# A change to a kernel

A Trainium2 kernel in raw Bass. Each change is traced through the code before it is run; then its result is given, and at the end why.

## The inputs

From the reference program:

~~~python
kernel_name = 'mk_gps_d2_gnn_r32_91c959'
~~~

The reference program's inputs, by name, type and shape:

~~~text
x: float32 [625, 256]
src: int32 [20625]
dst: int32 [20625]
edge_type_8: int32 [20625]
edge_weight1: float32 [20625, 1]
L0_gnn_basis: float32 [4, 256, 256]
L0_gnn_comp: float32 [8, 4]
L0_gnn_loop_weight: float32 [256, 256]
L0_gnn_bias_param: float32 [256]
L0_mix_Wq: float32 [256, 256]
L0_mix_bq: float32 [256]
L0_mix_Wk: float32 [256, 256]
L0_mix_bk: float32 [256]
L0_mix_Wv: float32 [256, 256]
L0_mix_bv: float32 [256]
L0_mix_Wo: float32 [256, 256]
L0_mix_bo: float32 [256]
L0_mix_W1: float32 [256, 1024]
L0_mix_b1: float32 [1024]
L0_mix_W2: float32 [1024, 256]
L0_mix_b2: float32 [256]
L0_mix_ln1_g: float32 [256]
L0_mix_ln1_b: float32 [256]
L0_mix_ln2_g: float32 [256]
L0_mix_ln2_b: float32 [256]
L0_ffn_Wr: float32 [256, 8]
L0_ffn_br: float32 [8]
L0_ffn_ln_g: float32 [8, 256]
L0_ffn_ln_b: float32 [8, 256]
L0_ffn_W1: float32 [8, 256, 1024]
L0_ffn_b1: float32 [8, 1024]
L0_ffn_W2: float32 [8, 1024, 256]
L0_ffn_b2: float32 [8, 256]
L1_gnn_W_bases: float32 [256, 128]
L1_gnn_W_comb: float32 [256, 96]
L1_gnn_b_comb: float32 [96]
L1_gnn_conv_bias: float32 [256]
L1_gnn_gn_weight: float32 [256]
L1_gnn_gn_bias: float32 [256]
L1_gnn_gn_mean_scale: float32 [256]
L1_mix_W_qk: float32 [2, 256, 256]
L1_mix_b_qk: float32 [2, 256]
L1_mix_W_v: float32 [256, 256]
L1_mix_b_v: float32 [256]
L1_mix_gamma: float32 [256]
L1_mix_beta: float32 [256]
L1_ffn_Wr: float32 [256, 64]
L1_ffn_br: float32 [64]
L1_ffn_W1: float32 [64, 256, 512]
L1_ffn_b1: float32 [64, 512]
L1_ffn_W2: float32 [64, 512, 256]
L1_ffn_b2: float32 [64, 256]
~~~

## The kernel

This version passes the check below. Parts that the changes do not touch are left out, as marked.

~~~python
from contextlib import ExitStack
import concourse.bass as bass
from concourse import mybir
F32 = mybir.dt.float32
BF16 = mybir.dt.bfloat16
I32 = mybir.dt.int32
U32 = mybir.dt.uint32
F16 = mybir.dt.float16
ALU = mybir.AluOpType
ACT = mybir.ActivationFunctionType
AX = mybir.AxisListType
N = 625
TP = 125
NT = N // TP
D = 256
KD = D // 128
NP = N + 1
HN = NP // 2
E = 20625
EP = 125
EC = E // EP
R0 = 8
NB0 = 4
DFF = 1024
E0, H0 = 8, 1024
E1, H1 = 64, 512
DB = 128
NH, NK, FH = 8, 12, 32
CAP = 64
NBLK = E0 + (2 * N - E0) // 128
NFULL = 14
SPARE = E1 * CAP
GC = 3
EG = EC // GC
WIN = 16
NW = -(-N // WIN)
NPAD = NW * WIN
KC = 3 * NB0 + 1
# ... lines 39 to 44 stand in the diff
NMB = -(-E // MB)
NDB = -(-NMB // 2)
# ... lines 47 to 55 left out
class Chain:
    def __init__(self, eng, sem):
        self.eng, self.sem, self.n, self.off = eng, sem, 0, None
    def mark(self, ins):
        self.n += 1
        ins.then_inc(self.sem, 1)
    def wait(self):
        self.eng.wait_ge(self.sem, self.n if self.off is None else self.off + self.n)
    def done(self, ins):
        self.mark(ins)
        self.wait()
    def enter(self, i, k):
        self.off, self.k, self.n0 = i * k, k, self.n
    def leave(self, count):
        assert self.n - self.n0 == self.k, (self.n - self.n0, self.k)
        self.n, self.off = self.n0 + self.k * count, None
def gps_kernel(nc, a):
    with ExitStack() as ctx:
        def sb(name, shape, dt=F32):
            return ctx.enter_context(nc.sbuf_tensor(name, shape, dt))
        def sem(name):
            return ctx.enter_context(nc.semaphore(name))
        ps = ctx.enter_context(nc.psum_tensor("ps", [128, 8, 512], F32))
        iota_f = sb("iota_f", [128, 128])
        iota16 = sb("iota16", [128, NPAD], F16)
        ident = sb("ident", [128, 128])
# ... lines 82 to 85 left out
        srcf = sb("srcf", [EP, EC])
        dstf = sb("dstf", [EP, EC])
        dstw = sb("dstw", [EP, EC])
        winlow = sb("winlow", [1, EG], I32)
        wide = sb("wide", [1, 1], I32)
        srcs = sb("srcs", [128, E // 128], I32)
        unsorted = sb("unsorted", [EP, 1])
# ... lines 93 to 112 left out
        basis = arena[:, 0:NB0 * KD * D].rearrange("p (b c d) -> p b c d", b=NB0, c=KD)
        adj5 = arena[0:TP, 6144:6144 + 5 * NT * NPAD].rearrange("p (k t n) -> p k t n", k=5, t=NT)
# ... lines 115 to 123 left out
        w1 = arena[:, 2048:2048 + KD * DFF].rearrange("p (c h) -> p c h", c=KD)
        w2 = arena[:, 2048 + KD * DFF:2048 + 2 * KD * DFF].rearrange("p (c d) -> p c d", c=DFF // 128)
        wr0 = sb("wr0", [128, KD, E0])
        wr1 = sb("wr1", [128, KD, E1])
        wbc = sb("wbc", [128, KD, DB + NH * NK])
        lwq, lwk, lwv = wq, wkv[:, :, 0:D], wkv[:, :, D:2 * D]
        x = sb("x", [TP, NT, D])
        xn = sb("xn", [TP, NT, D])
# ... lines 132 to 138 stand in the diff
        maskb = stage[:, :].bitcast(BF16)[:, 0:NT * N].rearrange("p (t n) -> p t n", t=NT)
        big = sb("big", [128, 8, NP])
        qphi = sb("qphi", [128, KD, NP])
        kphi_all = sb("kphi", [128, NT, D])
# ... lines 143 to 146 left out
        ksbd = sb("ksbd", [128, KD, 128])
        tmpf = sb("tmpf", [128, NP])
# ... lines 149 to 165 stand in the diff
        dinv = sb("dinv", [TP, NT])
        max5 = sb("max5", [128, 5])
# ... lines 168 to 178 left out
        get = sb("get", [TP, 2, NT], U32)
# ... lines 180 to 182 left out
        flat = big[:, :, :].rearrange("p a b -> p (a b)")
# ... lines 184 to 186 left out
        aflag = held_rows[0:EP, 1500:1583].bitcast(BF16)[:, 0:EC]
        srcpm = held_rows[0:EP, 1584:1584 + EC].bitcast(I32)
        dpm = held_rows[0:EP, 1752:1752 + EC].bitcast(I32)
        dnx = held_rows[0:EP, 1920:1920 + EC].bitcast(I32)
        dcmp = held_rows[0:EP, 2088:2088 + EC]
        src16 = held_rows[0:EP, 2256:2339].bitcast(F16)[:, 0:EC]
        span = held_rows[:, 2340:2344].rearrange("p (h k) -> p h k", h=2)
        glow, ghigh, gover = (held_rows[0:1, 2344 + k * EG:2344 + (k + 1) * EG] for k in range(3))
        raw128 = held_rows[:, 2512:2768].bitcast(I32).rearrange("p (h e) -> p h e", h=2)
        row128 = held_rows[:, 2768:3024].rearrange("p (h e) -> p h e", h=2)
# ... lines 197 to 203 left out
        ohs = flat[0:EP, 1296:1296 + GC * NPAD].bitcast(BF16).rearrange("p (s u n) -> p s u n", s=2, u=GC)
        weighted = flat[0:EP, 3216:3216 + GC * KC * WIN].bitcast(BF16).rearrange("p (s u k n) -> p s u k n", s=2, u=GC,
                                                                                k=KC)
# ... lines 207 to 214 stand in the diff
        arep = late[:, 1024:1792].bitcast(BF16).rearrange("p (s n) -> p s n", s=3)
        runs = late[:, 1792:2816].rearrange("p (s n) -> p s n", s=2)
# ... lines 217 to 235 left out
        zerow = zerob[:, :].bitcast(F32).unsqueeze(1)
# ... lines 237 to 252 left out
        xs = nc.dram_tensor("xs", [SPARE + 2 * N, D], F32, kind="Internal")
        fys = nc.dram_tensor("fys", [NBLK * 128, D], F32, kind="Internal")
# ... lines 255 to 258 left out
        ld_basis = sem("ld_basis")
        ld_w, ld_lw = sem("ld_w"), sem("ld_lw")
        consts_ready = sem("consts_ready")
        dchain, achain, pchain = sem("dve_step"), sem("act_step"), sem("pool_step")
        ld_lists, ld_comp, ld_qkv, ld_wo = sem("ld_lists"), sem("ld_comp"), sem("ld_qkv"), sem("ld_wo")
        types_ready, types_mm, types_out = sem("types_ready"), sem("types_mm"), sem("types_out")
# ... lines 265 to 270 stand in the diff
        wide_out = sem("wide_out")
        acc_zero, flushed, slow_step = sem("acc_zero"), sem("flushed"), sem("slow_step")
        e_oh, e_used, sums_out = sem("e_oh"), sem("e_used"), sem("sums_out")
        p_mm, p_out = sem("p_mm"), sem("p_out")
        lists_ready, lists_stored, ends_got = sem("lists_ready"), sem("lists_stored"), sem("ends_got")
# ... lines 276 to 287 left out
        tr_mm, tr_copied = sem("tr_mm"), sem("tr_copied")
        m_mm, m_out, m_pre, m_exp = sem("m_mm"), sem("m_out"), sem("m_pre"), sem("m_exp")
        m_relu = sem("m_relu")
# ... lines 291 to 305 left out
        xs_zero, put_ready, xs_put = sem("xs_zero"), sem("put_ready"), sem("xs_put")
# ... lines 307 to 320 left out
        def row(name, parts=TP):
            return rows[0:parts, ROWS.index(name), :]
# ... lines 323 to 327 left out
        n_w = 7
# ... lines 329 to 376 left out
        def _(sp):
# ... lines 378 to 417 left out
            sp.wait_ge(lists_ready, 2)
            sp.dma_start(src_list.ap().rearrange("(p c) -> p c", p=EP), src16[:, :]).then_inc(lists_stored, 16)
# ... lines 420 to 423 left out
            sp.dma_start(basis[:, :, :, :], a["L0_gnn_basis"].rearrange("b (c p) d -> p b c d", p=128)
                         ).then_inc(ld_basis, 16)
            sp.dma_start(wo[:, :, :], chunked(a["L0_mix_Wo"])).then_inc(ld_wo, 16)
# ... lines 427 to 433 stand in the diff
                             (wr1[:, :, :], chunked(a["L1_ffn_Wr"])),
                             (wbc[:, :, 0:DB], chunked(a["L1_gnn_W_bases"])),
                             (wbc[:, :, DB:], chunked(a["L1_gnn_W_comb"])),
                             (b2e1[:, :], a["L1_ffn_b2"])):
                sp.dma_start(dst, src).then_inc(ld_w, 16)
            sp.wait_ge(m_mm, 7)
# ... lines 440 to 522 left out
        def _(pool):
# ... lines 524 to 529 left out
            pool.tensor_copy(identb[:, :], ident[:, :]).then_inc(consts_ready, 1)
# ... lines 531 to 539 left out
            step.done(pool.memset(sameunit[:, :], 1.0))
            step.done(pool.affine_select(out=sameunit[:, :], in_=sameunit[:, :], compare_op=ALU.is_ge, fill=0.0,
# ... lines 542 to 548 stand in the diff
                    for t in range(NT):
                        pool.indirect_dma_start(xs.ap(), bass.IndirectOffsetOnAxis(ap=put[:, k, t:t + 1], axis=0),
                                                xn[:, t, :], None).then_inc(xs_put, 16)
# ... lines 552 to 557 left out
            pool.wait_ge(xs_zero, 16 * 5)
            dispatch(0)
            for q in range(2):
                pool.wait_ge(fy_stored[q], 16 * ((NFULL + 1 - q) // 2))
            def rest():
                for q in range(2):
                    pool.wait_ge(fy_stored[q], 16 * ((NBLK + 1 - q) // 2))
# ... lines 565 to 598 left out
        def _(pe):
# ... lines 600 to 610 left out
            def turned():
                pe.wait_ge(tr_copied, ntr[0])
# ... lines 613 to 631 left out
            pe.matmul(ps[0:EP, 3, 0:EG], ones[0:1, 0:EP], glow, start=True, stop=True).then_inc(ed_mm, 1)
            pe.wait_ge(comp_ready, 1)
            pe.wait_ge(types_out, 3)
            for q in range((NCU + 1) // 2):
                if q >= 3:
                    pe.wait_ge(coef_out, q - 2)
                for u in range(2 * q, min(2 * q + 2, NCU)):
# ... lines 639 to 649 stand in the diff
                nm[0] += 1
                m.then_inc(m_mm, 1)
            def feature_half(out, w, src, j, hf):
                for k in range(KD):
                    m = pe.matmul(out, w[:, k, j * 128:(j + 1) * 128], src[:, k, hf * HN:(hf + 1) * HN],
                                  start=(k == 0), stop=(k == KD - 1))
                return m
            def feature_major(w, src, j, b0):
# ... lines 658 to 665 stand in the diff
                    for k in range(KD):
                        m = pe.matmul(ps[0:TP, 6 + t // 2 % 2, (t % 2) * D:(t % 2 + 1) * D],
                                      xnT[:, k, t * TP:(t + 1) * TP], loopw[:, k, :], start=(k == 0),
                                      stop=(k == KD - 1))
                m.then_inc(adj_mm, 1)
            def turn_vectors():
                pe.wait_ge(ld_vec, 16 * n_vec)
                pe.wait_ge(sums_out, 2)
# ... lines 674 to 679 left out
            def queries(j):
                if j:
                    pe.wait_ge(m_out, 1)
                else:
                    turned()
                product(feature_major(wq, xnT, j, 6))
            def keys_values(t):
                pe.wait_ge(m_out, max(2, t + 1))
                for k in range(KD):
                    m = pe.matmul(ps[0:TP, 6 + t % 2, :], xnT[:, k, t * TP:(t + 1) * TP], wkv[:, k, :],
                                  start=(k == 0), stop=(k == KD - 1))
                product(m)
            def key_value_sums():
                pe.wait_ge(m_out, 7)
# ... lines 694 to 698 left out
            def attend(i):
                j, hf = i // 2, i % 2
                pe.wait_ge(m_out, 8 + i)
                pe.matmul(ps[:, 6, 0:HN], ksbd[:, j, :], qphi[:, j, hf * HN:(hf + 1) * HN], start=True, stop=True)
                product(pe.matmul(ps[:, 7, 0:HN], kvbd[:, j, :], qphi[:, j, hf * HN:(hf + 1) * HN],
                                  start=True, stop=True))
            def attended(t):
                pe.wait_ge(ld_wo, 16)
                pe.wait_ge(m_out, 12 if t < 2 else 12 + t - 1)
                for k in range(KD):
                    m = pe.matmul(ps[0:TP, 6 + t % 2, 0:D], xT2[:, k, t * TP:(t + 1) * TP], wo[:, k, :],
                                  start=(k == 0), stop=(k == KD - 1))
                product(m)
            def mixed_turn(j):
                pe.wait_ge(m_out, 17)
                pe.wait_ge(norm_ready, 2)
                turned()
                for t in range(NT):
                    m = pe.transpose(ps[:, 6 + t // 4, t % 4 * TP:(t % 4 + 1) * TP], ya[:, t, j * 128:(j + 1) * 128],
# ... lines 718 to 730 stand in the diff
            def window_sums(s, u, first):
                for t in range(NT):
                    at = s * 1536 + t * TCOL
                    m = pe.matmul(psflat[:, at:at + KC * WIN], ohs[:, s, u, t * TP:t * TP + 128],
                                  weighted[:, s, u].rearrange("p k n -> p (k n)"),
                                  start=first and t % 2 == 0, stop=False, skip_group_check=True)
                return m
            def narrow_groups():
# ... lines 739 to 750 stand in the diff
                    if w:
                        pe.wait_ge(flushed, w)
                    clear(range(3), 128)
                    with pe.Fori(0, EG) as i:
                        pe.wait_ge(e_oh, i + (w * EG + 1))
# ... lines 756 to 764 stand in the diff
                wide_groups()
                pe.nop()
            with pe.Else():
# ... lines 768 to 821 stand in the diff
                    for k in range(KD):
# ... lines 823 to 1158 left out
        def _(act):
            def sqrt_of(dst, src, count):
                act.wait_ge(var_ready, count)
                nc.scalar.activation(dst, src, ACT.Sqrt).then_inc(rstd_ready, 1)
            act.sem_inc(moe_act, 2)
# ... lines 1164 to 1170 left out
            for q in range((NCU + 1) // 2):
                act.wait_ge(coef_mm, q + 1)
# ... lines 1173 to 1209 stand in the diff
            def gates():
                moe["r"] += 1
# ... lines 1212 to 1227 left out
            def load_block(s, c):
                n_ = no(s, c, 0)
                act.dma_start(fx[:, c % 2, :], xs.ap()[bass.ds(n_ * 128, 128), :]).then_inc(fx_loaded[c % 2], 16)
# ... lines 1231 to 1324 left out
        def _(dve):
            v = nc.vector
            step = Chain(dve, dchain)
            done, mark = step.done, step.mark
            def mark_free(ins):
                ins.then_inc(mx_agg, 1)
# ... lines 1331 to 1336 stand in the diff
            ntr = [0]
            def turn(dst, b0=0):
# ... lines 1339 to 1351 left out
            def layernorm(dst, src, last=True):
                for t in range(NT):
                    mark(v.bn_stats(stats[:, t, :], src[:, t, :]))
                step.wait()
# ... lines 1356 to 1370 left out
            def all_tiles(name):
                return row(name).unsqueeze(1).to_broadcast([TP, NT, D])
            def affine(dst, g, b):
                done(tt(dst[:, :, :], dst[:, :, :], all_tiles(g), ALU.mult))
                return tt(dst[:, :, :], dst[:, :, :], all_tiles(b), ALU.add)
# ... lines 1376 to 1401 left out
            tt(compblk[:, :, :], compk[:, :].unsqueeze(1).to_broadcast([CU * R0, CU, KC]),
               sameunit[:, :].unsqueeze(2).to_broadcast([CU * R0, CU, KC]), ALU.mult).then_inc(comp_ready, 1)
            dve.wait_ge(ed_mm, 1)
            tt(types[:, :, :], ps[0:EP, 1, 0:EC].unsqueeze(2).to_broadcast([EP, EC, R0]),
               iota_f[0:EP, 0:R0].unsqueeze(1).to_broadcast([EP, EC, R0]), ALU.is_equal).then_inc(types_ready, 1)
# ... lines 1407 to 1410 left out
            done(v.tensor_reduce(ghigh, ps[0:1, 2, 256:256 + EC].rearrange("p (g u) -> p g u", u=GC), AX.X,
                                 ALU.max))
            dve.wait_ge(ed_low, 1)
# ... lines 1414 to 1440 stand in the diff
            def add_last(bank):
                return tt(x[:, 4, :], x[:, 4, :], ps[0:TP, bank, 0:D], ALU.add)
            def add_loop(part):
                dve.wait_ge(adj_mm, part + 1)
                (add_last(6) if part else add_four(6)).then_inc(sums_out, 1)
            def keep_vectors():
# ... lines 1447 to 1451 left out
                step.wait()
                dve.wait_ge(tr_copied, ntr[0])
                dve.wait_ge(sums_out, 2)
                done(tt(x[:, :, :], x[:, :, :], row("gbias").unsqueeze(1).to_broadcast([TP, NT, D]), ALU.add))
                mark(v.memset(vext[:, :, :, 128:129], 1.0))
            def queries(j):
                dve.wait_ge(m_mm, j + 1)
# ... lines 1459 to 1491 left out
            def attend(i):
                j, hf = i // 2, i % 2
                dve.wait_ge(m_mm, 9 + i)
                t3 = tmpf[:, hf * HN:(hf + 1) * HN]
                done(v.tensor_scalar(t3, ps[:, 6, 0:HN], 1e-6, None, ALU.add))
                done(v.reciprocal(t3, t3))
                tt(xT2[:, j, hf * HN:(hf + 1) * HN], ps[:, 7, 0:HN], t3, ALU.mult).then_inc(m_out, 1)
                dve.wait_ge(m_out, 9 + i)
            def attended(t):
                dve.wait_ge(m_mm, 13 + t)
                done(tt(ya[:, t, :], ps[0:TP, 6 + t % 2, 0:D], row("bo"), ALU.add))
                tt(ya[:, t, :], ya[:, t, :], xn[:, t, :], ALU.add).then_inc(m_out, 1)
            def first_norm():
                dve.wait_ge(m_out, 17)
                layernorm(ya, ya, last=False)
                affine(ya, "ln1_g", "ln1_b").then_inc(norm_ready, 1)
                nnorm[0] += 1
                dve.wait_ge(norm_ready, nnorm[0])
            def mixed_turn(j):
                ntr[0] += 1
# ... lines 1512 to 1526 stand in the diff
            def weigh_window(chain, s, cols):
                chain.done(tt(ohw[:, s], iota_f[0:EP, 0:WIN].unsqueeze(1).to_broadcast([EP, GC, WIN]),
                              cols.unsqueeze(2).to_broadcast([EP, GC, WIN]), ALU.is_equal))
            def spread_window(s, at):
                return tt(weighted[:, s], ohw[:, s].unsqueeze(2).to_broadcast([EP, GC, KC, WIN]),
                          coef[:, at, :].unsqueeze(3).to_broadcast([EP, GC, KC, WIN]), ALU.mult)
            def one_hot(s, u, col):
# ... lines 1534 to 1567 stand in the diff
                sums = psflat[0:TP, 0:NT * TCOL].rearrange("p (t n) -> p t n", t=NT)
                for w in range(NW):
                    wide_step.done(v.tensor_scalar(dstw[:, :], dstf[:, :], float(w * WIN), None, ALU.subtract))
                    with dve.Fori(0, EG) as i:
                        wide_step.enter(i, 1)
                        dve.wait_ge(e_used, i + (w * EG + 1))
                        at = bass.ds(i * GC, GC)
# ... lines 1575 to 1577 left out
                        spread_window(0, at).then_inc(e_oh, 1)
                        wide_step.leave(EG)
                    dve.wait_ge(e_used, (w + 1) * EG + 1)
                    win = slice(w * WIN, (w + 1) * WIN)
                    v.tensor_copy(adj5[:, 0:5, :, win], rows_of(sums, 0, 5)).then_inc(slow_flush, 1)
# ... lines 1583 to 1585 left out
                    dve.wait_ge(slow_flush, 3 * w + 2)
                    tt(adj5[:, 0:4, :, win], adj5[:, 0:4, :, win], rows_of(sums, 9, 13), ALU.add
# ... lines 1588 to 1620 stand in the diff
                dve.wait_ge(r_mm, r0 + 1)
                step.done(tt(lg[:, :, 0:ne], ps[0:TP, 6, 0:NT * ne].rearrange("p (t e) -> p t e", t=NT),
                             rb[0:TP, :].unsqueeze(1).to_broadcast([TP, NT, ne]), ALU.add))
                for k in range(2):
# ... lines 1625 to 1627 left out
                    step.wait()
                    for t in range(NT):
                        mark(v.max_index(i8[:, t, :], m8[:, t, :], cur[:, t, 0:ne]))
                    step.wait()
# ... lines 1632 to 1765 left out
            def one_hot(i):
                d = PE_DB[i]
                n = min(2 * MB, E - d * 2 * MB)
                dve.wait_ge(srep_loaded[i % 2], 16 * (i // 2 + 1))
                if i >= 2:
                    dve.wait_ge(msg_mm, min(2 * PE_DB[i - 2] + 2, NMB))
                for t in range(NT):
                    m = v.tensor_scalar(onehot[:, i % 2, t, 0:n], srep[:, i % 2, 0:n], nodeid[:, t:t + 1], None,
                                        ALU.is_equal)
                m.then_inc(onehot_ready, 1)
# ... lines 1776 to 1825 left out
            def queries():
                for j in range(KD):
                    dve.wait_ge(l_mm, j + 1)
                    c = VCOL["bqk"] + j
                    v.tensor_scalar(qphi[:, j, :].rearrange("p (b n) -> p b n", b=2), ps[:, 2 * j:2 * j + 2, 0:HN],
                                    vecs[:, c:c + 1], None, ALU.add).then_inc(l_out, 1)
# ... lines 1832 to 2052 left out
~~~

## The check

Each version is built for the chip and then run in the instruction-level simulator with its race detector on. The run must end, and the outputs must be finite and agree with the reference within bounds. A version can fail by a data race, a semaphore race, a deadlock, NaN or inf, wrong values, a read of memory that it has not written, or a refusal by the build. The simulator fills memory that was never written with NaN and refuses most reads of bytes that still belong to an earlier tile.

## Change 1, to the kernel above

~~~diff
--- before.py
+++ after.py
@@ -39,6 +39,8 @@
 CU = 15
 NCU = EC // CU
 TCOL = 256
+PARTS = ((0, 2), (2, 4), (4, 5))
+READY = (26, 48)
 ROWCH = (128, EC - 128)
 BIG = 2.0 ** 120
 MB = 512
@@ -132,7 +134,8 @@
         xnT = sb("xnT", [128, KD, NP])
         xT2 = sb("xT2", [128, KD, NP])
         ya = sb("ya", [TP, NT, D])
-        yb = sb("yb", [TP, NT, D])
+        yb_all = sb("yb", [128, NT, D])
+        yb = yb_all[0:TP]
         stats = sb("stats", [TP, NT, 6])
         mv = sb("mv", [TP, NT, 2])
         rstd = sb("rstd", [TP, NT])
@@ -149,17 +152,18 @@
         scr = sb("scr", [128, NP])
         tmpg = scr
         tmpr = scr[0:TP, 0:2 * D]
-        lg = sb("lg", [TP, NT, E1])
-        lg2 = sb("lg2", [TP, NT, E1])
-        m8 = sb("m8", [TP, NT, 8])
-        i8 = sb("i8", [TP, NT, 8], U32)
-        i8f = sb("i8f", [TP, NT, 8])
+        picks = sb("picks", [TP, 3 * NT * E1 + 3 * NT * 8])
+        lg, lg2, comb = (picks[:, k * NT * E1:(k + 1) * NT * E1].rearrange("p (t e) -> p t e", t=NT)
+                         for k in range(3))
+        m8, i8, i8f = (picks[:, 3 * NT * E1 + k * NT * 8:3 * NT * E1 + (k + 1) * NT * 8].rearrange(
+            "p (t e) -> p t e", t=NT) for k in range(3))
+        i8 = i8.bitcast(U32)
         gate = sb("gate", [TP, NT, 4])
-        comb = sb("comb", [TP, NT, E1])
-        combT = sb("combT", [128, N])
+        weights = sb("weights", [128, NT * NH * NK + N + 1])
+        combT = weights[:, NT * NH * NK:NT * NH * NK + N]
         bas = yb
         basT = combT
-        wgt = sb("wgt", [TP, NT, NH * NK])
+        wgt = weights[0:TP, 0:NT * NH * NK].rearrange("p (t k) -> p t k", t=NT)
         agg = big[0:TP, :, :].rearrange("p a b -> p (a b)")[:, 0:NT * 3 * DB].rearrange("p (t n) -> p t n", t=NT)
         aggmT = xT2[:, 0, 0:N]
         deg = sb("deg", [TP, NT])
@@ -207,8 +211,11 @@
         ohw = flat[0:EP, 3840:3840 + GC * WIN].bitcast(BF16).rearrange("p (s u n) -> p s u n", s=2, u=GC)
         coef = flat[0:EP, 3888:3888 + 1073].bitcast(BF16)[:, 0:EC * KC].rearrange("p (c k) -> p c k", k=KC)
         psflat = ps[:, :, :].rearrange("p b n -> p (b n)")
-        gT = [qphi[:, :, :], kphi_all[:, :, :].rearrange("p t d -> p (t d)")[:, 0:KD * NP].rearrange(
-            "p (c n) -> p c n", c=KD)]
+        sums_kept = [region[0:EP, 0:NT * KC * WIN].rearrange("p (t n) -> p t n", t=NT) for region in (picks, weights)]
+        gT = [region[:, 0:KD * 2 * TP].rearrange("p (c n) -> p c n", c=KD) for region in (tmpf, scr)]
+        hid = [region[:, j * NP:(j + 1) * NP] for region in (
+            qphi[:, :, :].rearrange("p c n -> p (c n)"), kphi_all[:, :, :].rearrange("p t d -> p (t d)"),
+            yb_all[:, :, :].rearrange("p t d -> p (t d)"), flat) for j in range(KD)]
         onehot = stage[:, :].bitcast(BF16).rearrange("p (s t n) -> p s t n", s=2, t=NT)
         late = shared[:, 8192:8192 + 4096]
         srep = late[0:TP, 0:1024].bitcast(F16).rearrange("p (s n) -> p s n", s=2)
@@ -265,6 +272,7 @@
         coef_mm, coef_out, comp_ready, unit_mask = (sem("coef_mm"), sem("coef_out"), sem("comp_ready"),
                                                     sem("unit_mask"))
         row_ready, row_mm = sem("row_ready"), sem("row_mm")
+        sums_out2, p_added = sem("sums_out2"), sem("p_added")
         flush_step, slow_flush = sem("flush_step"), sem("slow_flush")
         g_mm, g_out, g_used = sem("g_mm"), sem("g_out"), sem("g_used")
         edges_ready, ed_mm, ed_low, ed_out = sem("edges_ready"), sem("ed_mm"), sem("ed_low"), sem("ed_out")
@@ -427,7 +435,7 @@
             sp.wait_ge(lists_stored, 48)
             sp.wait_ge(row_mm, 1)
             sp.wait_ge(coef_out, 6)
-            sp.wait_ge(wide_out, 1)
+            sp.wait_ge(wide_out, 2)
             for dst, src in ((w1[:, :, :], chunked(a["L0_mix_W1"])),
                              (w2[:, :, :], chunked(a["L0_mix_W2"])),
                              (wr0[:, :, :], chunked(a["L0_ffn_Wr"])),
@@ -542,7 +550,32 @@
                                          base=0, pattern=[[-R0, CU]], channel_multiplier=1))
             pool.affine_select(out=sameunit[:, :], in_=sameunit[:, :], compare_op=ALU.is_ge, fill=0.0, base=R0 - 1,
                                pattern=[[R0, CU]], channel_multiplier=-1).then_inc(unit_mask, 1)
-            pool.memset(adj5[:, :, :, :], 0.0).then_inc(acc_zero, 1)
+            pool.memset(adj5[:, 3:5, :, :], 0.0).then_inc(acc_zero, 1)
+            def rows_of(g, k0, k1):
+                return sums_kept[g % 2][:, :, k0 * WIN:k1 * WIN].rearrange("p t (k n) -> p k t n", n=WIN)
+            def add_sums(g):
+                low = pool.value_load(winlow[0:1, g:g + 1], min_val=0, max_val=N - 1)
+                win = bass.ds(low, WIN)
+                pool.wait_ge(sums_out2, g + 1)
+                if g:
+                    pool.wait_ge(flushed, g)
+                pool.tensor_tensor(adj5[:, 0:5, :, win], adj5[:, 0:5, :, win], rows_of(g, 0, 5), ALU.add
+                                   ).then_inc(flush_step, 1)
+                pool.wait_ge(flush_step, 2 * g + 1)
+                pool.tensor_tensor(adj5[:, 0:4, :, win], adj5[:, 0:4, :, win], rows_of(g, 5, 9), ALU.add
+                                   ).then_inc(flush_step, 1)
+                pool.wait_ge(flush_step, 2 * g + 2)
+                pool.tensor_tensor(adj5[:, 0:4, :, win], adj5[:, 0:4, :, win], rows_of(g, 9, 13), ALU.add
+                                   ).then_inc(flushed, 1)
+            pool.wait_ge(ed_out, 2)
+            pool.wait_ge(acc_zero, 2)
+            spread = pool.value_load(wide[0:1, 0:1], min_val=0, max_val=E)
+            with pool.If(spread < 1):
+                for g in range(EG):
+                    add_sums(g)
+                pool.nop()
+            with pool.Else():
+                pool.nop()
             def dispatch(n):
                 pool.wait_ge(put_ready, n + 1)
                 for k in range(2):
@@ -639,11 +672,6 @@
                     m = pe.matmul(ps[0:EP, 5 + q % 3, (u % 2) * CU * KC:(u % 2 + 1) * CU * KC], typesT[:, u, :],
                                   compblk[:, :, :].rearrange("p c k -> p (c k)"), start=True, stop=True)
                 m.then_inc(coef_mm, 1)
-            pe.wait_ge(row_ready, 1)
-            pe.wait_ge(coef_out, 6)
-            for h, n in ((0, 128), (1, 32)):
-                m = pe.transpose(ps[:, 5, h * 128:h * 128 + n], row128[0:n, h, :], ident[0:n, 0:n])
-            m.then_inc(row_mm, 1)
             pe.wait_ge(ed_out, 2)
             nm = [0]
             def product(m):
@@ -658,8 +686,15 @@
                 for hf in range(2):
                     m = feature_half(ps[:, b0 + hf, 0:HN], w, src, j, hf)
                 return m
+            def list_rows():
+                pe.wait_ge(row_ready, 1)
+                pe.wait_ge(coef_out, 6)
+                for h, n in ((0, 128), (1, 32)):
+                    m = pe.transpose(ps[:, 6, h * 128:h * 128 + n], row128[0:n, h, :], ident[0:n, 0:n])
+                m.then_inc(row_mm, 1)
             def loop_product(part):
                 pe.wait_ge(ld_qkv, 64)
+                pe.wait_ge(wide_out, 2)
                 if part:
                     pe.wait_ge(sums_out, 1)
                 for t in (range(4), (4,))[part]:
@@ -718,13 +753,65 @@
                                      ident[0:TP, 0:TP])
                 m.then_inc(tr_mm, 1)
                 ntr[0] += 1
-            between = {1: [lambda: loop_product(0)], 2: [lambda: loop_product(1)], 4: [turn_vectors], 6: [lambda: queries(0)], 8: [lambda: queries(1)],
-                       11: [lambda: keys_values(0)], 13: [lambda: keys_values(1)], 15: [lambda: keys_values(2)],
-                       17: [lambda: keys_values(3)], 19: [lambda: keys_values(4)], 22: [key_value_sums],
-                       25: [lambda: attend(0)], 27: [lambda: attend(1)], 29: [lambda: attend(2)],
-                       31: [lambda: attend(3)], 34: [lambda: attended(0)], 35: [lambda: attended(1)],
-                       36: [lambda: attended(2)], 37: [lambda: attended(3)], 38: [lambda: attended(4)],
-                       48: [lambda: mixed_turn(0)], 50: [lambda: mixed_turn(1)]}
+            def hidden_half(i):
+                if i == 0:
+                    turned()
+                    pe.wait_ge(ld_w, 16 * n_w)
+                if i >= 2:
+                    pe.wait_ge(m_relu, i - 1)
+                product(feature_half(ps[:, 6 + i % 2, 0:HN], w1, xT2, i // 2, i % 2))
+            def mixed(t):
+                pe.wait_ge(m_relu, 16)
+                if t >= 2:
+                    pe.wait_ge(m_out, 17 + t - 1)
+                for k in range(8):
+                    m = pe.matmul(ps[0:TP, 6 + t % 2, 0:D], hid[k][:, t * TP:(t + 1) * TP], w2[:, k, :],
+                                  start=(k == 0), stop=(k == 7))
+                product(m)
+            def aggregate(part, b, c):
+                i = part * 8 + b * KD + c
+                t0, t1 = PARTS[part]
+                if i % 8 == 0:
+                    pe.wait_ge(flushed, READY[part] if part < 2 else EG)
+                    pe.wait_ge(ld_basis, 16)
+                    pe.wait_ge(m_out, 17 if part == 0 else 22)
+                if i:
+                    pe.wait_ge(g_out, i)
+                for s in range(NT):
+                    m = pe.matmul(ps[:, 6, 0:(t1 - t0) * TP], xn[:, s, c * 128:(c + 1) * 128],
+                                  adj5[:, b, s, t0 * TP:t1 * TP], start=(s == 0), stop=(s == NT - 1))
+                m.then_inc(g_mm, 1)
+            def project(part, b):
+                t0, t1 = PARTS[part]
+                pe.wait_ge(g_out, part * 8 + KD * (b + 1))
+                if b == 0 and part:
+                    pe.wait_ge(p_added, part)
+                for t in range(t0, t1):
+                    for c in range(KD):
+                        m = pe.matmul(ps[0:TP, 7, (t - t0) * D:(t - t0 + 1) * D],
+                                      gT[b % 2][:, c, (t - t0) * TP:(t - t0 + 1) * TP], basis[:, b, c, :],
+                                      start=(b == 0 and c == 0 and t == t0), stop=False, skip_group_check=True)
+                m.then_inc(g_used, 1)
+            def part_steps(part):
+                steps = []
+                for b in range(NB0):
+                    for c in range(KD):
+                        steps.append(lambda b=b, c=c: aggregate(part, b, c))
+                        if b and c == 0:
+                            steps.append(lambda b=b: project(part, b - 1))
+                steps.append(lambda: project(part, NB0 - 1))
+                return steps
+            order = [(0, list_rows), (1, lambda: loop_product(0)), (2, lambda: loop_product(1)), (3, turn_vectors),
+                     (4, lambda: queries(0)), (6, lambda: queries(1))]
+            order += [(7 + t, lambda t=t: keys_values(t)) for t in range(NT)]
+            order += [(13, key_value_sums)]
+            order += [(15 + i, lambda i=i: attend(i)) for i in range(4)]
+            order += [(19 + t, lambda t=t: attended(t)) for t in range(NT)]
+            order += [(READY[0] + 1 + i // 2, f) for i, f in enumerate(part_steps(0))]
+            order += [(35, lambda: mixed_turn(0)), (36, lambda: mixed_turn(1))]
+            order += [(37 + i // 3, lambda i=i: hidden_half(i)) for i in range(16)]
+            order += [(43 + t, lambda t=t: mixed(t)) for t in range(NT)]
+            order += [(READY[1] + 1 + i // 2, f) for i, f in enumerate(part_steps(1))]
             def clear(banks, parts):
                 for b in banks:
                     pe.matmul(ps[0:parts, b, :], zerob[:, 0:parts], zerob[:, :], start=True, stop=True)
@@ -739,12 +826,13 @@
                 for g in range(EG):
                     pe.wait_ge(e_oh, g + 1)
                     if g >= 2:
-                        pe.wait_ge(flushed, g - 1)
+                        pe.wait_ge(sums_out2, g - 1)
                     for u in range(GC):
                         m = window_sums(g % 2, u, u == 0)
                     m.then_inc(e_used, 1)
-                    for piece in between.get(g, ()):
-                        piece()
+                    for at, piece in order:
+                        if at == g:
+                            piece()
             def wide_groups():
                 pe.sem_inc(e_used, 1)
                 for w in range(NW):
@@ -756,9 +844,9 @@
                         for u in range(GC):
                             m = window_sums(0, u, False)
                         m.then_inc(e_used, 1)
-                for g in sorted(between):
-                    for piece in between[g]:
-                        piece()
+                pe.sem_inc(flushed, EG - NW)
+                for at, piece in order:
+                    piece()
             spread = pe.value_load(wide[0:1, 0:1], min_val=0, max_val=E)
             counts = ntr[0], nm[0]
             with pe.If(spread > 0):
@@ -768,54 +856,8 @@
                 ntr[0], nm[0] = counts
                 narrow_groups()
                 pe.nop()
-            def hidden_half(i):
-                if i >= 3:
-                    pe.wait_ge(m_relu, i - 2)
-                product(feature_half(ps[:, 5 + i % 3, 0:HN], w1, xT2, i // 2, i % 2))
-            def mixed(t):
-                pe.wait_ge(m_relu, 16)
-                if t >= 3:
-                    pe.wait_ge(m_out, 17 + t - 2)
-                for k in range(8):
-                    m = pe.matmul(ps[0:TP, 5 + t % 3, 0:D], big[:, k, t * TP:(t + 1) * TP], w2[:, k, :],
-                                  start=(k == 0), stop=(k == 7))
-                product(m)
-            def aggregate(i):
-                b, c, hf = i // 4, i // 2 % 2, i % 2
-                if i >= 2:
-                    pe.wait_ge(g_out, i - 1)
-                for s in range(NT):
-                    m = pe.matmul(ps[:, 3 + i % 2, 0:HN], xn[:, s, c * 128:(c + 1) * 128],
-                                  adj5[:, b, s, hf * HN:(hf + 1) * HN], start=(s == 0), stop=(s == NT - 1))
-                m.then_inc(g_mm, 1)
-            def project(b):
-                pe.wait_ge(g_out, 4 * b + 4)
-                for t in range(NT):
-                    for c in range(KD):
-                        m = pe.matmul(ps[0:TP, t // 2, (t % 2) * D:(t % 2 + 1) * D], gT[b % 2][:, c, t * TP:(t + 1) * TP],
-                                      basis[:, b, c, :], start=(b == 0 and c == 0 and t % 2 == 0), stop=False,
-                                      skip_group_check=True)
-                m.then_inc(g_used, 1)
-            turned()
-            pe.wait_ge(ld_w, 16 * n_w)
-            pe.wait_ge(sums_out, 3)
-            pe.wait_ge(ld_basis, 16)
-            for i in range(16):
-                hidden_half(i)
-                if i % 4 == 3:
-                    aggregate(i // 4)
-            for i in range(4, 8):
-                aggregate(i)
-            for t in range(NT):
-                mixed(t)
-            project(0)
-            for i in range(8, 12):
-                aggregate(i)
-            project(1)
-            for i in range(12, 16):
-                aggregate(i)
-            project(2)
-            project(3)
+            for step in part_steps(2):
+                step()
             moe = dict(h=0, y=0, r=0)
             def router(ne, w_r, b2, logits_src):
                 for t in range(NT):
@@ -1173,37 +1215,63 @@
                 n = min(2, NCU - 2 * q) * CU
                 nc.scalar.copy(coef[:, 2 * q * CU:2 * q * CU + n, :].rearrange("p c k -> p (c k)"),
                                ps[0:EP, 5 + q % 3, 0:n * KC]).then_inc(coef_out, 1)
-            for j in range(KD):
+            def query_exp(j):
                 act.wait_ge(m_pre, j + 1)
                 nc.scalar.activation((tmpf, tmpg)[j][:, :], (tmpf, tmpg)[j][:, :], ACT.Exp).then_inc(m_exp, 1)
-            for q in range(4):
-                act.dma_start(xs.ap()[0:SPARE, :].rearrange("(q p r) d -> q p r d", q=4, p=128)[q],
-                              zerow.to_broadcast([128, SPARE // 512, D])).then_inc(xs_zero, 16)
-            act.dma_start(fys.ap()[NFULL * 128:NBLK * 128, :].rearrange("(p r) d -> p r d", p=128),
-                          zerow.to_broadcast([128, NBLK - NFULL, D])).then_inc(xs_zero, 16)
-            for t in range(NT):
+            def zero_rows():
+                for q in range(4):
+                    act.dma_start(xs.ap()[0:SPARE, :].rearrange("(q p r) d -> q p r d", q=4, p=128)[q],
+                                  zerow.to_broadcast([128, SPARE // 512, D])).then_inc(xs_zero, 16)
+                act.dma_start(fys.ap()[NFULL * 128:NBLK * 128, :].rearrange("(p r) d -> p r d", p=128),
+                              zerow.to_broadcast([128, NBLK - NFULL, D])).then_inc(xs_zero, 16)
+            def key_exp0(t):
                 act.wait_ge(m_pre, 3 + t)
                 nc.scalar.activation(tmpr[:, (t % 2) * D:(t % 2 + 1) * D], tmpr[:, (t % 2) * D:(t % 2 + 1) * D],
                                      ACT.Exp).then_inc(m_exp, 1)
-            sqrt_of(rstd[:, :], rstd[:, :], 2)
-            def keep_aggregate(i):
-                b, c, hf = i // 4, i // 2 % 2, i % 2
-                act.wait_ge(g_mm, i + 1)
-                if b >= 2 and i % 4 == 0:
-                    act.wait_ge(g_used, b - 1)
-                nc.scalar.copy(gT[b % 2][:, c, hf * HN:(hf + 1) * HN], ps[:, 3 + i % 2, 0:HN]).then_inc(g_out, 1)
-            for i in range(16):
+            def keep_hidden_half(i):
                 act.wait_ge(m_mm, 18 + i)
                 c = VCOL["b1"] + i // 2
-                nc.scalar.activation(big[:, i // 2, i % 2 * HN:(i % 2 + 1) * HN], ps[:, 5 + i % 3, 0:HN], ACT.Relu,
+                nc.scalar.activation(hid[i // 2][:, i % 2 * HN:(i % 2 + 1) * HN], ps[:, 6 + i % 2, 0:HN], ACT.Relu,
                                      bias=vecs[:, c:c + 1]).then_inc(m_relu, 1)
-                if i % 4 == 3:
-                    keep_aggregate(i // 4)
-            for i in range(4, 12):
-                keep_aggregate(i)
-            sqrt_of(rstd[:, :], rstd[:, :], 3)
-            for i in range(12, 16):
-                keep_aggregate(i)
+            def keep_aggregate(part, b, c):
+                act.wait_ge(g_mm, part * 8 + b * KD + c + 1)
+                if c == 0 and part * NB0 + b >= 2:
+                    act.wait_ge(g_used, part * NB0 + b - 1)
+                n = (PARTS[part][1] - PARTS[part][0]) * TP
+                nc.scalar.copy(gT[b % 2][:, c, 0:n], ps[:, 6, 0:n]).then_inc(g_out, 1)
+            def kept_part(part):
+                return [lambda b=b, c=c: keep_aggregate(part, b, c) for b in range(NB0) for c in range(KD)]
+            def keep_sums(g):
+                act.wait_ge(e_used, g + 1)
+                if g >= 2:
+                    act.wait_ge(flushed, g - 1)
+                at = g % 2 * 1536
+                nc.scalar.copy(sums_kept[g % 2],
+                               psflat[0:TP, at:at + NT * TCOL].rearrange("p (t n) -> p t n", t=NT)[:, :, 0:KC * WIN]
+                               ).then_inc(sums_out2, 1)
+            order = [(4, lambda: query_exp(0)), (6, lambda: query_exp(1))]
+            order += [(7 + t, lambda t=t: key_exp0(t)) for t in range(NT)]
+            order += [(13, zero_rows), (25, lambda: sqrt_of(rstd[:, :], rstd[:, :], 2))]
+            agg_at = [i for i in range(12) if i not in (3, 6, 9, 11)]
+            order += [(READY[0] + 1 + agg_at[i] // 2, f) for i, f in enumerate(kept_part(0))]
+            order += [(37 + i // 3, lambda i=i: keep_hidden_half(i)) for i in range(16)]
+            order += [(48, lambda: sqrt_of(rstd[:, :], rstd[:, :], 3))]
+            order += [(READY[1] + 1 + agg_at[i] // 2, f) for i, f in enumerate(kept_part(1))]
+            act.wait_ge(ed_out, 2)
+            spread = act.value_load(wide[0:1, 0:1], min_val=0, max_val=E)
+            with act.If(spread < 1):
+                for g in range(EG):
+                    keep_sums(g)
+                    for at, piece in order:
+                        if at == g:
+                            piece()
+                act.nop()
+            with act.Else():
+                for at, piece in order:
+                    piece()
+                act.nop()
+            for step in kept_part(2):
+                step()
             for n in (4, 5):
                 sqrt_of(rstd[:, :], rstd[:, :], n)
             moe = dict(r=0)
@@ -1331,6 +1399,7 @@
             def tt(out, p, q, op):
                 return v.tensor_tensor(out, p, q, op)
             v.memset(zerob[:, :], 0.0).then_inc(consts_ready, 1)
+            v.memset(adj5[:, 0:3, :, :], 0.0).then_inc(acc_zero, 1)
             for dst in (xnT, xT2, qphi):
                 mark(v.memset(dst[:, :, N:NP], 0.0))
             step.wait()
@@ -1414,27 +1483,33 @@
             done(tt(ghigh, ghigh, glow, ALU.subtract))
             mark(v.tensor_copy(winlow[:, :], glow))
             done(v.tensor_scalar(gover, ghigh, float(WIN), None, ALU.is_ge))
+            for part in range(2):
+                done(v.tensor_scalar(ghigh[:, READY[part]:EG], glow[:, READY[part]:EG], float(PARTS[part][1] * TP), None,
+                                     ALU.is_lt))
+                done(tt(gover[:, READY[part]:EG], gover[:, READY[part]:EG], ghigh[:, READY[part]:EG], ALU.max))
             v.tensor_reduce(wide[:, :], gover, AX.X, ALU.max).then_inc(ed_out, 1)
             dve.wait_ge(ed_mm, 2)
             tt(dstw[:, :].rearrange("p (g u) -> p g u", u=GC),
                dstf[:, :].rearrange("p (g u) -> p g u", u=GC),
                ps[0:EP, 3, 0:EG].unsqueeze(2).to_broadcast([EP, EG, GC]), ALU.subtract).then_inc(ed_out, 1)
             dve.wait_ge(ed_out, 2)
-            dve.wait_ge(ld_lists, 96)
-            mark(v.tensor_copy(src16[:, :], srcpm))
-            mark(v.tensor_copy(row128[:, 0, :], raw128[:, 0, :]))
-            v.tensor_copy(row128[0:32, 1, :], raw128[0:32, 1, :]).then_inc(row_ready, 1)
-            done(v.memset(dcmp[:, :], 0.0))
-            mark(tt(dcmp[0:EP, 0:EC - 1], dpm[:, 0:EC - 1], dnx[:, 0:EC - 1], ALU.not_equal))
-            done(tt(dcmp[0:EP - 1, EC - 1:EC], dpm[0:EP - 1, EC - 1:EC], dnx[0:EP - 1, EC - 1:EC], ALU.not_equal))
-            v.tensor_scalar(aflag[:, :], dcmp[:, :], -BIG, None, ALU.mult).then_inc(lists_ready, 2)
-            dve.wait_ge(lists_ready, 2)
-            done(v.memset(dcmp[:, :], 0.0))
-            mark(tt(dcmp[0:EP, 0:EC - 1], dpm[:, 0:EC - 1], dnx[:, 0:EC - 1], ALU.is_gt))
-            done(tt(dcmp[0:EP - 1, EC - 1:EC], dpm[0:EP - 1, EC - 1:EC], dnx[0:EP - 1, EC - 1:EC], ALU.is_gt))
-            v.tensor_reduce(unsorted[:, :], dcmp[:, :], AX.X, ALU.add).then_inc(wide_out, 1)
-            dve.wait_ge(row_mm, 1)
-            mark(v.tensor_copy(srcs[:, 0:160], ps[:, 5, 0:160]))
+            def edge_lists():
+                dve.wait_ge(ld_lists, 96)
+                mark(v.tensor_copy(src16[:, :], srcpm))
+                mark(v.tensor_copy(row128[:, 0, :], raw128[:, 0, :]))
+                v.tensor_copy(row128[0:32, 1, :], raw128[0:32, 1, :]).then_inc(row_ready, 1)
+                done(v.memset(dcmp[:, :], 0.0))
+                mark(tt(dcmp[0:EP, 0:EC - 1], dpm[:, 0:EC - 1], dnx[:, 0:EC - 1], ALU.not_equal))
+                done(tt(dcmp[0:EP - 1, EC - 1:EC], dpm[0:EP - 1, EC - 1:EC], dnx[0:EP - 1, EC - 1:EC], ALU.not_equal))
+                v.tensor_scalar(aflag[:, :], dcmp[:, :], -BIG, None, ALU.mult).then_inc(lists_ready, 2)
+                dve.wait_ge(lists_ready, 2)
+                done(v.memset(dcmp[:, :], 0.0))
+                mark(tt(dcmp[0:EP, 0:EC - 1], dpm[:, 0:EC - 1], dnx[:, 0:EC - 1], ALU.is_gt))
+                done(tt(dcmp[0:EP - 1, EC - 1:EC], dpm[0:EP - 1, EC - 1:EC], dnx[0:EP - 1, EC - 1:EC], ALU.is_gt))
+                v.tensor_reduce(unsorted[:, :], dcmp[:, :], AX.X, ALU.add).then_inc(wide_out, 1)
+            def keep_rows_list():
+                dve.wait_ge(row_mm, 1)
+                v.tensor_copy(srcs[:, 0:160], ps[:, 6, 0:160]).then_inc(wide_out, 1)
             def add_four(b0):
                 return tt(x[:, 0:4, :], x[:, 0:4, :], ps[0:TP, b0:b0 + 2, :].rearrange("p b (t d) -> p (b t) d", t=2),
                           ALU.add)
@@ -1512,15 +1587,34 @@
                 dve.wait_ge(tr_mm, ntr[0])
                 mark(v.tensor_copy(xT2[:, j, 0:4 * TP], ps[:, 6, 0:4 * TP]))
                 v.tensor_copy(xT2[:, j, 4 * TP:N], ps[:, 7, 0:TP]).then_inc(tr_copied, 1)
-            between = {2: [lambda: add_loop(0)], 3: [lambda: add_loop(1)], 5: [keep_vectors], 7: [lambda: queries(0)], 9: [lambda: queries(1)],
-                       12: [lambda: keys_values(0)], 14: [lambda: keys_values(1)], 16: [lambda: keys_values(2)],
-                       18: [lambda: keys_values(3)], 20: [lambda: keys_values(4)], 23: [key_value_sums],
-                       26: [lambda: attend(0)], 28: [lambda: attend(1)], 30: [lambda: attend(2)],
-                       32: [lambda: attend(3)], 35: [lambda: attended(0)], 36: [lambda: attended(1)],
-                       37: [lambda: attended(2)], 38: [lambda: attended(3)], 39: [lambda: attended(4)],
-                       43: [first_norm], 49: [lambda: mixed_turn(0)], 51: [lambda: mixed_turn(1)]}
-            dve.wait_ge(acc_zero, 1)
-            flushes = Chain(dve, flush_step)
+            def mixed(t):
+                dve.wait_ge(m_mm, 34 + t)
+                tt(ya[:, t, :], ya[:, t, :], ps[0:TP, 6 + t % 2, 0:D], ALU.add).then_inc(m_out, 1)
+            def add_bias():
+                done(tt(ya[:, :, :], ya[:, :, :], all_tiles("b2"), ALU.add))
+            def second_norm():
+                dve.wait_ge(m_out, 22)
+                layernorm(ya, ya, last=False)
+                done(affine(ya, "ln2_g", "ln2_b"))
+                done(tt(x[:, :, :], x[:, :, :], ya[:, :, :], ALU.add))
+            def add_part(part):
+                t0, t1 = PARTS[part]
+                dve.wait_ge(g_used, NB0 * (part + 1))
+                m = tt(x[:, t0:t1, :], x[:, t0:t1, :],
+                       ps[0:TP, 7, 0:(t1 - t0) * D].rearrange("p (t d) -> p t d", t=t1 - t0), ALU.add)
+                m.then_inc(p_added, 1)
+                dve.wait_ge(p_added, part + 1)
+            order = [(0, edge_lists), (1, keep_rows_list), (2, lambda: add_loop(0)), (3, lambda: add_loop(1)),
+                     (4, keep_vectors), (5, lambda: queries(0)), (6, lambda: queries(1))]
+            order += [(7 + t, lambda t=t: keys_values(t)) for t in range(NT)]
+            order += [(14, key_value_sums)]
+            order += [(15 + i, lambda i=i: attend(i)) for i in range(4)]
+            order += [(19 + t, lambda t=t: attended(t)) for t in range(NT)]
+            order += [(24, first_norm), (34, lambda: add_part(0)), (35, lambda: mixed_turn(0)),
+                      (36, lambda: mixed_turn(1)), (37, add_bias)]
+            order += [(43 + t, lambda t=t: mixed(t)) for t in range(NT)]
+            order += [(48, second_norm), (EG - 1, lambda: add_part(1))]
+            dve.wait_ge(acc_zero, 2)
             wide_step = Chain(dve, slow_step)
             def rows_of(sums, k0, k1):
                 return sums[:, :, k0 * WIN:k1 * WIN].rearrange("p t (k n) -> p k t n", n=WIN)
@@ -1534,34 +1628,19 @@
                 return v.tensor_scalar(ohs[:, s, u, :], iota16[0:EP, :], col, None, ALU.is_equal)
             def narrow_groups():
                 for g in range(EG + 2):
-                    f, s = g - 2, g % 2
-                    sums = psflat[0:TP, s * 1536:s * 1536 + NT * TCOL].rearrange("p (t n) -> p t n", t=NT)
-                    if f >= 0:
-                        low = dve.value_load(winlow[0:1, f:f + 1], min_val=0, max_val=N - 1)
-                        win = bass.ds(low, WIN)
-                        dve.wait_ge(e_used, f + 1)
-                        if f:
-                            dve.wait_ge(flushed, f)
-                        flushes.mark(tt(adj5[:, 0:5, :, win], adj5[:, 0:5, :, win], rows_of(sums, 0, 5), ALU.add))
+                    if g >= 2:
+                        dve.wait_ge(e_used, g - 1)
                     if g < EG:
+                        s = g % 2
+                        weigh_window(wide_step, s, dstw[:, g * GC:(g + 1) * GC])
+                        for u in range(GC):
+                            one_hot(s, u, srcf[:, g * GC + u:g * GC + u + 1])
                         dve.wait_ge(coef_out, min(g * GC // (2 * CU) + 1, 6))
-                        weigh_window(flushes, s, dstw[:, g * GC:(g + 1) * GC])
-                        one_hot(s, 0, srcf[:, g * GC:g * GC + 1])
-                    if f >= 0:
-                        flushes.wait()
-                        flushes.mark(tt(adj5[:, 0:4, :, win], adj5[:, 0:4, :, win], rows_of(sums, 5, 9), ALU.add))
-                    if g < EG:
-                        one_hot(s, 1, srcf[:, g * GC + 1:g * GC + 2])
-                        one_hot(s, 2, srcf[:, g * GC + 2:g * GC + 3])
-                    if f >= 0:
-                        flushes.wait()
-                        tt(adj5[:, 0:4, :, win], adj5[:, 0:4, :, win], rows_of(sums, 9, 13), ALU.add
-                           ).then_inc(flushed, 1)
-                    if g < EG:
                         spread_window(s, slice(g * GC, (g + 1) * GC)).then_inc(e_oh, 1)
-                    if f >= 0:
-                        for piece in between.get(f, ()):
-                            piece()
+                    if g >= 2:
+                        for at, piece in order:
+                            if at == g - 2:
+                                piece()
                 dve.wait_ge(flushed, EG)
             def wide_groups():
                 dve.wait_ge(coef_out, 6)
@@ -1588,33 +1667,23 @@
                        ).then_inc(slow_flush, 1)
                     dve.wait_ge(slow_flush, 3 * w + 3)
                     v.memset(held[:, :], 0.0).then_inc(flushed, 1)
-                for g in sorted(between):
-                    for piece in between[g]:
-                        piece()
+                for at, piece in order:
+                    piece()
             spread = dve.value_load(wide[0:1, 0:1], min_val=0, max_val=E)
             counts = step.n, nsq[0], nnorm[0], ntr[0]
-            with dve.If(spread > 0):
-                wide_groups()
+            with dve.If(spread < 1):
+                narrow_groups()
                 dve.nop()
             with dve.Else():
                 step.n, nsq[0], nnorm[0], ntr[0] = counts
-                narrow_groups()
+                wide_step.n = 0
+                wide_groups()
                 dve.nop()
             v.memset(held[:, :], 0.0).then_inc(sums_out, 1)
             for s in range(NT):
                 tt(adjT[:, s, s * TP:(s + 1) * TP], adjT[:, s, s * TP:(s + 1) * TP], ident[0:TP, 0:TP],
                    ALU.add).then_inc(adj_ready, 1)
-            for t in range(NT):
-                dve.wait_ge(m_mm, 34 + t)
-                done(tt(yb[:, t, :], ps[0:TP, 5 + t % 3, 0:D], row("b2"), ALU.add))
-                tt(yb[:, t, :], yb[:, t, :], ya[:, t, :], ALU.add).then_inc(m_out, 1)
-            dve.wait_ge(m_out, 22)
-            layernorm(yb, yb, last=False)
-            done(affine(yb, "ln2_g", "ln2_b"))
-            done(tt(x[:, :, :], x[:, :, :], yb[:, :, :], ALU.add))
-            dve.wait_ge(g_used, 4)
-            mark(add_four(0))
-            done(add_last(2))
+            add_part(2)
             moe = dict(y=0, r=0, x=0, g=0)
             def router(ne, rb, kept):
                 r0 = moe["r"]
~~~

### Trace

1. Hunks in diff order.
- Constants `PARTS`, `READY = (26, 48)`.
- `yb` becomes a view of `yb_all`. `lg/lg2/comb/m8/i8/i8f` move into `picks`, and `combT/wgt` into `weights`.
- `sums_kept` lies over `picks`/`weights`, `gT` over `tmpf`/`scr`, and `hid` over qphi, kphi, yb_all and flat.
- New semaphores `sums_out2`, `p_added`. SP waits `wide_out` 2.
- Pool: half of the adj5 memset, then `add_sums` under an If.
- PE: `list_rows` moves to bank 6. Hidden, mixed, aggregate and project become pieces in banks 6 and 7, placed by `order`. The old tail leaves.
- ACT: `keep_sums` and its own `order`.
- DVE: memset of adj5 0:3, part checks folded into `gover`, `edge_lists`, `add_part`, a new `narrow_groups`, swapped If branches.

2. Sizes. EC=165, EG=55, NW=40, NPAD=640, KC=13. `sums_kept` needs 5*13*16=1040 columns. `picks` has 3*320+120=1080 and `weights` has 480+626=1106, on 125 and 128 partitions. `gT` needs 2*250=500 of 626. `hid` needs 1252: qphi has 1252, kphi 1280, yb_all 1280, and flat columns 0 to 1251 end before `ohs` at 1296. These fit.

3. Does the Pool flush keep order? For group g, `flush_step` is waited at 2g+1 and 2g+2 after one and two increments, then `flushed` reaches g+1. The operands are SBUF only, legal for GpSimd. `winlow` and `wide` are finished before `ed_out` 2. `acc_zero` counts 2 (Pool and DVE memsets), and Pool waits 2. Windows end at most at 624+16=640. `pool.wait_ge(sums_out2, g + 1)` covers the ACT copy, and ACT waits `flushed` g-1 before refilling slot g%2. Closed.

4. Do the window banks hold? Group g uses banks 0-2 or 3-5. PE waits `sums_out2` g-1 before group g, so ACT has copied group g-2. DVE waits `e_used` g-1 before rewriting `ohs[s]` and `weighted[s]`. Bank 5 also held coefficients. Group 1 is its first window use, and `list_rows` waits `coef_out` 6 before it. Closed.

5. First trips, looking for a deadlock. DVE runs piece p in iteration p+2, after `e_oh` p+3 and after waiting `e_used` p+1. PE piece 0 waits `row_ready`; DVE gives it in iteration 2, needing `e_used` 1, incremented before the piece. PE piece 1 waits `wide_out` 2; DVE iteration 3 gives it, needing `e_used` 2 and `row_mm` 1. PE piece 2 waits `sums_out` 1, from DVE piece 2, needing `e_used` 3. All meet.

6. ACT at g=4 blocks on `m_pre` 1, from DVE iteration 7, which needs `e_used` 6. Group 5 needs `sums_out2` 4, already there. At g=25 ACT's sqrt serves DVE piece 24 in iteration 26. PE group 25 needs `e_oh` 26, issued in iteration 25. No cycle.

7. Part 0 runs on PE at g=27 to 32: twelve steps, projects at indices 3, 6, 9, 11, matching `agg_at`. Aggregate i waits `g_out` i, so bank 6 is free. The first waits `flushed` 26 and `m_out` 17. Groups from 26 on have low >= 250, or `gover` sends the run to the wide path, so columns 0:250 are settled. ACT's copy for b=2 waits `g_used` 1, and for part 1, b=0, it waits `g_used` 3, the last reader of `gT[0]`. Closed on actual window addresses.

8. Bank 7 after part 0. `project(0, b)` leaves tiles 0 and 1 in `ps[0:TP, 7, 0:512]`. The reader is DVE `add_part(0)`: it waits `g_used` 4, reads `ps[0:TP, 7, 0:(t1 - t0) * D]`, and increments `p_added`. It stands at `(34, lambda: add_part(0))`. Which PE instruction writes bank 7 next?

9. It is `mixed_turn(0)` at PE `(35, ...)`: `ps[:, 6 + t // 4, ...]` with t=4 gives bank 7, columns 0:125. Its waits are `pe.wait_ge(m_out, 17)`, `pe.wait_ge(norm_ready, 2)` and `turned()`. `m_out` 17 comes from DVE piece 23. `norm_ready` 2 comes from `first_norm`, piece 24. `tr_copied` at the old `ntr[0]` counts copies of earlier turns, since part 0 makes none. None of these follows `add_part(0)`.

10. Could the group semaphores order them? DVE piece 34 runs in iteration 36, after it has issued `e_oh` 37. PE reaches piece 35 after group 35, which needs only `e_oh` 36, issued in DVE iteration 35. `sums_out2` 34 comes from ACT copying group 33, which depends on PE and on Pool's `flushed`, not on DVE's add. Only an increment from DVE iteration 37 (`e_oh` 38, PE group 37) would follow `add_part(0)`. By then both mixed turns have been reached.

11. Is `p_added` waited elsewhere on PE before then? The only wait is in `project`, under `if b == 0 and part`, so first in part 1 at g=49 or later. `mixed_turn(1)` waits for the copy of turn 0, and DVE makes that copy at piece 35, after `add_part(0)`, so the second turn is ordered. The first is not. The body of `mixed_turn` is printed whole, and no wait in it covers the read.

12. The consequence: PE writes bank 7, partitions 0-127, while DVE may still be reading, or has yet to read, columns 0:125. The Trainium skill on PSUM says a TensorE write and a VectorE read in one bank and quadrant at once raise a collision, and that such accesses must be guarded by semaphore per bank. If the write comes first, tile 0's sum is also lost. In the wide branch PE again runs `mixed_turn(0)` straight after part 0 with no wait on `add_part(0)`, so the gap exists on both paths.

13. Remaining places. Hidden halves 0 and 1 wait `turned()` and `ld_w`; half i>=2 waits `m_relu` i-1, so banks 6 and 7 alternate safely. `mixed(t)` for t>=2 waits `m_out` 16+t, the DVE add of t-2. Part 1 waits `m_out` 22, so banks 6 and 7 are free. Part 2's first project waits `p_added` 2. DVE piece 48 waits for the ACT sqrt at 48, which needs only `e_used` 49. The wide branch adds 15 to `flushed`, giving 55. Omitted alias lines in `arena` might bear on the early DVE memset; nothing printed shows a clash.

14. Weighing. Counts and deadlock checks hold. The one fault found is the unordered pair on bank 7: PE `mixed_turn(0)` write against DVE `add_part(0)` read. It exists by dependency on both branches, so a race detector should report it before any value comparison. Wrong values would be the second form. The forecast is a data race.

Verdict before the run: it fails with a data race (chance of passing: 7 in 100).

### Result

The version failed with a data race.

~~~text
PsumBankConflict: PSUM bank conflict (core 0): PE WRITE(ps) and the earlier DVE READ(ps) both use PSUM bank 7, partitions 0-31, and nothing orders them: the earlier instruction is DVE instruction #334 and engine PE is only synchronized with DVE instructions through #328.
Prior Instruction I-10724 : DVE TensorTensor wait:S[g_used]>=4 out=[dt.float32@x_set:[[1280, 125], [1, 512]]] in=[dt.float32@x_set:[[1280, 125], [1, 512]], dt.float32@ps_set+3584:[[4096, 125], [1, 512]]] op=AluOpType.add  update:S[p_added]++1
Current Instruction I-4783 :  PE Matmult out=[dt.float32@ps_set+3584:[[4096, 128], [1, 125]]] in=[dt.float32@ident_set:[[128, 125], [1, 125]], dt.float32@ya_set+1024:[[1280, 125], [1, 128]]] start_tensor_calc=True stop_tensor_calc=True is_transpose=True tile_size=(128, 128) tile_position=(0, 0)  update:S[tr_mm]++1
~~~

## Trying a fix

Steps 8 to 12 found this fault: DVE instruction #334 is `add_part(0)`, with `S[g_used]>=4` and the read at `ps_set+3584`, bank 7; I-4783 is the t=4 transpose of `mixed_turn(0)`. PE must wait for `p_added` 1.

~~~diff
--- before.py
+++ after.py
@@ -747,4 +747,5 @@
             def mixed_turn(j):
                 pe.wait_ge(m_out, 17)
+                pe.wait_ge(p_added, 1)
                 pe.wait_ge(norm_ready, 2)
                 turned()
~~~

The first `p_added` increment belongs to the bank 7 read, so the wait orders the transpose after it on both branches. DVE reaches `add_part(0)` needing only `e_used` 35 and `g_used` 4, both given by PE before its piece 35, so no cycle arises. The second increment needs `g_used` 8, which PE gives later. The main risk is a hidden fault in reused memory whose other users stand in left-out lines. Chance of passing: 80 in 100.

The patched version passed the check.

The run confirms the wait on the branch that the test's inputs take; the wide branch was not shown to run, and the patched version was not run on a chip. The patch cures the fault. It gives up the overlap of the first turn with the add, that of the four transposes into bank 6 included, which did not need the wait; in the second turn the wait is already met.

In the forecast, "needing only `e_used` 35 and `g_used` 4" is false: iteration 36 also waits `coef_out` 4. ACT raises that count before its first group, so no cycle follows.

## Why change 1 failed

The rule is on the Trainium skill's PSUM page: accesses by two engines to one bank and quadrant need a semaphore, whichever columns they touch. Before the change `project` wrote banks 0 to 2 and `mixed_turn` used banks 6 and 7, so the two never met.

A chip could be harmed (not run). An overlap raises `PSUM_COLLISION` and corrupts the read; an earlier PE write destroys part of tile 0's sum.

The trace in hindsight. The forecast of the trace was right, and by the true cause. Steps 8 to 11 decided it. Two slips change nothing.

Step 1: "half of the adj5 memset" is false; Pool clears `adj5[:, 3:5]`, two slabs of five. Step 13: the ACT sqrt "needs only `e_used` 49" is false; `keep_sums(48)` also waits `flushed` 47, and `sqrt_of` waits `var_ready` 3.

The patched version settles for the simulator the doubts about deadlock and about the left-out `arena` aliases, on the branch the test's inputs take. The wide-branch gap of step 12 follows from the code; no run shown tests it.

To carry over. When accumulation moves into PSUM banks shared with other interleaved pieces, find for each drained bank and quadrant the next access by another engine. Check that a wait at or before that access on its engine covers, directly or through other engines, an increment attached to the instruction that drains the bank, to a later compute instruction of the draining engine or to an explicit drain instruction after it, not merely one from earlier work on that engine or one on a trailing nop with neither a wait that covers that instruction nor an explicit drain before it.
